# A change to a kernel

A Trainium2 kernel in Tile. Each change is traced through the code before it is run; then its result is given, and at the end why.

## The inputs

From the reference program:

~~~python
kernel_name = 'mk_gnn_preln_d1_gnn_r8_e1dc40'
_drawn_inputs = setup_inputs
def setup_inputs(seed: int=0):
    np.random.seed(seed)
    _w = jnp.asarray
    def _rec_inputs():
        import jax
        import jax.numpy as jnp
        _gk = jax.random.key(seed)
        x = -0.000202 + 1 * jax.random.normal(jax.random.fold_in(_gk, 1), (12500, 128), jnp.float32)
        src = jax.random.randint(jax.random.fold_in(_gk, 2), (200000,), 0, 12500, jnp.int32)
        dst = jax.random.randint(jax.random.fold_in(_gk, 3), (200000,), 0, 12500, jnp.int32)
        _o = jnp.argsort(dst, stable=True)
        src = src[_o]
        dst = dst[_o]
        edge_attr_128 = -8.16379e-05 + 0.999858 * jax.random.normal(jax.random.fold_in(_gk, 12), (200000, 128), jnp.float32)
        edge_weight = jax.random.uniform(jax.random.fold_in(_gk, 13), (200000,), jnp.float32, 0.0, 0.999998)
        return (x, src, dst, edge_attr_128, edge_weight)
    x, src, dst, edge_attr_128, edge_weight = _rec_inputs()
    def _L0_gnn_setup():
        import jax, jax.numpy as jnp
        import numpy as np
        N_NODES = 6250
        N_EDGES = 100000
        D = 128
        EPS = 1e-12
        key = jax.random.key(seed)
        ks = jax.random.split(key, 12)
        s = 1.0 / np.sqrt(D)
        return {'node_features': jax.random.normal(ks[0], (N_NODES, D), jnp.float32), 'edge_features': jax.random.normal(ks[1], (N_EDGES, D), jnp.float32), 'src': jax.random.randint(ks[2], (N_EDGES,), 0, N_NODES, jnp.int32), 'dst': jax.random.randint(ks[3], (N_EDGES,), 0, N_NODES, jnp.int32), 'edge_weight_raw': jax.random.uniform(ks[4], (N_EDGES,), jnp.float32), 'W_pool': jax.random.normal(ks[5], (D, D), jnp.float32) * s, 'b_pool': jnp.zeros((D,), jnp.float32), 'W1_self': jax.random.normal(ks[6], (D, D), jnp.float32) * s, 'W1_neigh': jax.random.normal(ks[7], (D, D), jnp.float32) * s, 'b1': jnp.zeros((D,), jnp.float32), 'W2_self': jax.random.normal(ks[8], (D, D), jnp.float32) * s, 'W2_neigh': jax.random.normal(ks[9], (D, D), jnp.float32) * s, 'b2': jnp.zeros((D,), jnp.float32)}
    _L0_gnn_all = _L0_gnn_setup()
    _L0_gnn_in = {k: v for k, v in _L0_gnn_all.items() if k in ('W_pool', 'b_pool', 'W1_self', 'W1_neigh', 'b1', 'W2_self', 'W2_neigh', 'b2')}
    del _L0_gnn_all
    return {'x': x, 'src': src, 'dst': dst, 'edge_attr_128': edge_attr_128, 'edge_weight': edge_weight, 'L0_gnn_W_pool': _L0_gnn_in['W_pool'], 'L0_gnn_b_pool': _L0_gnn_in['b_pool'], 'L0_gnn_W1_self': _L0_gnn_in['W1_self'], 'L0_gnn_W1_neigh': _L0_gnn_in['W1_neigh'], 'L0_gnn_b1': _L0_gnn_in['b1'], 'L0_gnn_W2_self': _L0_gnn_in['W2_self'], 'L0_gnn_W2_neigh': _L0_gnn_in['W2_neigh'], 'L0_gnn_b2': _L0_gnn_in['b2']}
def setup_inputs(seed=0):
    import zlib
    import numpy as np
    out = dict(_drawn_inputs(seed))
    spreads = {'L0_gnn_b_pool': (0.0, 0.8), 'L0_gnn_b1': (0.0, 0.8), 'L0_gnn_b2': (0.0, 0.1)}
    factors = {'edge_weight': 8.0, 'L0_gnn_W_pool': 8.0, 'L0_gnn_W1_neigh': 8.0, 'L0_gnn_W2_neigh': 8.0}
    for name, (base, spread) in spreads.items():
        noise = np.random.default_rng([zlib.crc32(name.encode()), seed]).standard_normal(out[name].shape)
        drawn = base * np.exp(spread * noise) if base else spread * noise
        out[name] = jnp.asarray(drawn.astype(out[name].dtype))
    for name, factor in factors.items():
        out[name] = (out[name] * factor).astype(out[name].dtype)
    return out
~~~

## The kernel

This version passes the check below. Parts that the changes do not touch are left out, as marked.

~~~python
from contextlib import ExitStack
import concourse.bass as bass
import concourse.tile as tile
from concourse import mybir
from concourse._compat import with_exitstack
F32 = mybir.dt.float32
BF16 = mybir.dt.bfloat16
I16 = mybir.dt.int16
I32 = mybir.dt.int32
U8 = mybir.dt.uint8
AF = mybir.ActivationFunctionType
OP = mybir.AluOpType
AX = mybir.AxisListType
PSUM = bass.MemoryType.PSUM
DRAM = bass.MemoryType.DRAM
P = 128
D = 128
G = 512
Q = 4
LW = 48
LAG = 4
NEG = -3.0e38
# ... lines 23 to 28 left out
FIRST = 17
RING = 8
LATE = 4
EARLY = 3
WIDE = 18
LESS = 3 * WIDE
MID = 14
LEAST = LESS + 4 * MID
TABLES_AT = (8320, 58688)
BURST = 16
HIGH = 1.0e30
KEPT = 4
# ... lines 41 to 43 left out
ADDED = PART_AT[-1] + PART
# ... lines 45 to 47 left out
def gnn_kernel(ctx, tc, x, src, dst, ew, w_pool, b_pool, w1s, w1n, b1, w2s, w2n, b2, out):
    nc = tc.nc
    N = x.shape[0]
    E = src.shape[0]
    HI = -(-N // P)
    NP = HI * P
    NF = N // P
    GF, TAIL = divmod(E, G)
    NG = GF + 1
    NT = -(-NG // P)
    RHO = N * G / E
    assert GF > LESS and NT == 4 and TAIL > 0 and TAIL % Q == 0 and E % SLOW_B == 0 and D == x.shape[1]
    const = ctx.enter_context(tc.tile_pool(name="const", bufs=1))
# ... lines 61 to 67 stand in the diff
    h0T, h1T = (a[:, :NP].rearrange("p (t n) -> p t n", n=P) for a in (one_way, other_way))
    agg1, agg2 = other_way, one_way
    turned_to = {"1s": one_way[:, :NP], "2s": other_way[:, :NP]}
# ... lines 71 to 76 stand in the diff
    bases = const.tile([1, NT * P], I32)
    unfit = const.tile([1, 1], I32)
    W = {name: const.tile([P, D], F32, name=f"w_{name}") for name in ("pool", "1s", "1n", "2s", "2n")}
    bp_all, b1_all, b2_all = (const.tile([P, D], F32, name=f"b_{i}") for i in range(3))
    ident = const.tile([P, P], F32)
    cols = const.tile([P, 2, LW], F32)
    both = ExitStack()
    rp = both.enter_context(tc.tile_pool(name="rows", bufs=1))
    gp = both.enter_context(tc.tile_pool(name="eg", bufs=1))
    prep = ExitStack()
    wk = prep.enter_context(tc.tile_pool(name="n0", bufs=2))
    ps = prep.enter_context(tc.tile_pool(name="n0p", bufs=2, space=PSUM))
    prep.enter_context(tc.manual_schedule())
    def node_groups():
        for t0 in range(0, HI, Q):
            yield t0, min(Q, HI - t0)
# ... lines 93 to 105 left out
    mid = ring[:RING] + ring[RING + 2:RING + 4] + ring[-NT:]
    assert len(ring) == WIDE and len(mid) == MID and FIRST < WIDE
    def buffer(g, wide):
        if not wide:
            return full[g % len(full)]
        if WIDE <= g < WIDE + 3:
            k = g - WIDE
            return (work(f"f{k}").rearrange("p (q d) -> p q d", d=D) if k < 2 else ewT[:, 1])
        h = g if g < WIDE else g - 3
        if h < LESS:
            return ring[h % WIDE]
        return mid[(h - LESS) % MID] if h < LEAST else full[(h - LEAST) % len(full)]
    dr = rp.tile([P, NT, G + 2], I32)
    er = rp.tile([P, NT, G], F32)
    sr = w2T.bitcast(I32).rearrange("p t q n -> p t (q n)")
    nc.vector.memset(sr[:, NT - 1, :], 0)
# ... lines 122 to 141 stand in the diff
    def runs(a, t0, n, q):
        return a[t0 * P:(t0 + n) * P, :].rearrange("(b p q) d -> p b (q d)", p=P, q=q)
    def in_runs(a, q):
        return a.rearrange("p (b q) d -> p b (q d)", q=q)
    def strided(a, t, n):
        t0 = t - t % n
        return a[:, t0 * P:(t0 + n) * P].rearrange("d (p q) -> d q p", q=n)[:, t % n, :]
    def load_x(t0, n):
        n = min(n, HI - t0)
# ... lines 151 to 166 left out
    bp_col = rp.tile([P, 1], F32)
# ... lines 168 to 175 left out
        for tl, b in ((b1_all, b1), (b2_all, b2)):
# ... lines 177 to 187 left out
    nc.gpsimd.iota(cols[:, 1, :], pattern=[[1, LW]], base=1, channel_multiplier=0,
                   allow_small_or_imprecise_dtypes=True)
    need = rp.tile([P, NT], F32)
    nc.gpsimd.iota(need, pattern=[[P, NT]], base=-LAG, channel_multiplier=1,
                   allow_small_or_imprecise_dtypes=True)
    nc.gpsimd.memset(agg1[:, NP:], 0.0)
    nc.vector.tensor_scalar(ident, diff, 0.0, None, op0=OP.is_equal)
    shift = {}
    for name, at in (("up", 1), ("up_wrap", 1 - P), ("down", -1), ("down_wrap", P - 1)):
        shift[name] = rp.tile([P, P], F32, name=f"shift_{name}")
        nc.vector.tensor_scalar(shift[name], diff, float(at), None, op0=OP.is_equal)
    nc.vector.tensor_scalar(need, need, RHO, None, op0=OP.mult)
    late_nodes = rp.tile([P, LATE], F32)
    nc.gpsimd.iota(late_nodes, pattern=[[P, LATE]], base=(HI - LATE) * P, channel_multiplier=1,
                   allow_small_or_imprecise_dtypes=True)
# ... lines 203 to 209 stand in the diff
    nc.vector.memset(ones_r, 1.0)
    def work(name, n=G, dtype=F32):
        return rp.tile([P, n], dtype, name=f"r_{name}")
    def columns(get, f, n):
        pt = get()
        for j in range(n):
            nc.tensor.transpose(pt[:, j, :], f[:, j * P:(j + 1) * P], ident)
        return pt[:, :n, :]
    def carried(get, a, t, near, wrap, step):
        pe = get()[:, 0, 0:1]
        nc.tensor.matmul(pe, shift[near], a[:, t + 1:t + 2], start=True, stop=False)
        nc.tensor.matmul(pe, shift[wrap], a[:, t + 1 + step:t + 2 + step], start=False, stop=True)
        return pe
    def backwards(a):
        return bass.AP(tensor=a.tensor, offset=a.offset + G - 1, ap=[list(a.ap[0]), [-1, G]])
    def pairs(a):
        return a.rearrange("p (c two) -> p c two", two=2)
    def beside(get, f):
# ... lines 228 to 235 stand in the diff
        nc.vector.tensor_copy(begin, cur[:, 0:1])
        less = work("real", 1)
        nc.vector.tensor_scalar(less, begin, 1.0, None, op0=OP.subtract)
        pn = beside(get, cur)
# ... lines 240 to 248 stand in the diff
        yield
        loc = work("f1")
        nc.vector.scalar_tensor_tensor(loc, pn, less, last, op0=OP.subtract, op1=OP.mult)
        yield
        pe = get()[0:1, 0, :]
        nc.tensor.matmul(pe, begin, ident, start=True, stop=True)
        yield
        nc.vector.tensor_copy(bases[0:1, t * P:(t + 1) * P], pe)
        pt = columns(get, er[:, t, :], Q)
        yield
        nc.scalar.activation(ewT[:, t], pt, AF.Copy)
        yield
        pw = beside(get, er[:, t, :])
        yield
        nc.vector.tensor_tensor_scan(pw, goes, pw, 0.0, op0=OP.mult, op1=OP.add)
        nc.vector.tensor_copy(sums[:, t + 1:t + 2], pw[:, G - 1:G])
        yield
        pe = carried(get, sums, t, "up", "up_wrap", -1)
        yield
        first = work("first", 1)
        nc.vector.tensor_copy(first, pe)
        yield
        pw = beside(get, er[:, t, :])
        yield
        nc.vector.tensor_tensor_scan(pw, goes, pw, first, op0=OP.mult, op1=OP.add)
        yield
        nc.vector.tensor_tensor(er[:, t, :], pw, last, OP.mult)
# ... lines 276 to 284 stand in the diff
        nc.vector.reciprocal(inv[:, :G // 4], inv[:, :G // 4])
        yield
        nc.scalar.activation(lastT[:, t], pt, AF.Copy)
        yield
        nc.vector.reciprocal(inv[:, G // 4:], inv[:, G // 4:])
        pt = columns(get, inv, Q // 2)
        yield
        nc.scalar.activation(invT[:, t], pt, AF.Copy)
    def edges2(get, t):
        before, cur, behind = (dr[:, t, i:i + G] for i in range(3))
        begin = work("first", 1)
        nc.vector.tensor_copy(begin, cur[:, 0:1])
        pn = beside(get, cur)
        yield
        goes = work("goes", dtype=BF16)
        nc.vector.tensor_tensor(goes, pn, before, OP.is_equal)
        yield
        last = work("last", dtype=BF16)
        nc.vector.tensor_tensor(last, pn, behind, OP.not_equal)
        yield
        loc = work("f1")
        nc.vector.tensor_scalar(loc, pn, begin, None, op0=OP.subtract)
        yield
        pt = columns(get, loc, Q)
# ... lines 309 to 313 left out
        nc.vector.tensor_tensor_scan(pc, goes, pc, 0.0, op0=OP.mult, op1=OP.add)
# ... lines 315 to 323 left out
        nc.vector.tensor_tensor_scan(pc, goes, pc, first, op0=OP.mult, op1=OP.add)
        yield
        fw = work("f0")
        nc.vector.scalar_tensor_tensor(fw, er[:, t, :], TINY, pc, op0=OP.max, op1=OP.mult)
        yield
        pr = get().rearrange("p q n -> p (q n)")
# ... lines 330 to 333 left out
    def edges3(get, t):
        cur, behind = (dr[:, t, i:i + G] for i in (1, 2))
        pn = beside(get, cur)
# ... lines 337 to 357 left out
        pt = columns(get, bw, Q)
        yield
        nc.vector.tensor_tensor(w2T[:, t], pt, ewT[:, t], OP.mult)
    def fitness(get, t):
        before, cur, behind = (dr[:, t, i:i + G] for i in range(3))
        begin = work("first", 1)
        nc.vector.tensor_copy(begin, cur[:, 0:1])
        pn = beside(get, cur)
        yield
        wrong = work("goes", dtype=BF16)
# ... lines 368 to 371 left out
        loc = work("f1")
        nc.vector.tensor_scalar(loc, pn, float(N - 1), begin, op0=OP.min, op1=OP.subtract)
        last = work("last", dtype=BF16)
# ... lines 375 to 377 left out
        for j, at in enumerate(PART_AT):
# ... lines 379 to 383 left out
        for j, at in enumerate(PART_AT):
            c = slice(j * P, (j + 1) * P)
            nc.vector.tensor_scalar(wrong[:, c], pn[:, c], begin, float(at), op0=OP.subtract, op1=OP.is_lt)
        yield
        early = work("early", 1)
        nc.vector.tensor_reduce(early, wrong, axis=AX.X, op=OP.max)
        yield
        one = work("one", 1)
        nc.vector.tensor_tensor(one, before[:, 0:1], behind[:, G - 1:G], OP.is_equal)
        real = work("real", 1)
        nc.vector.tensor_scalar(real, begin, float(PAST), None, op0=OP.is_lt)
        nc.vector.tensor_tensor(bad[:, t, 2:3], one, real, OP.mult)
        nc.vector.tensor_tensor(bad[:, t, 7:8], early, real, OP.mult)
        nc.vector.tensor_tensor(bad[:, t, 3:4], begin, need[:, t:t + 1], OP.is_lt)
        yield
        after = work("after", 1)
        nc.vector.tensor_scalar(after, behind[:, G - 1:G], float(N), begin, op0=OP.min, op1=OP.subtract)
        nc.vector.tensor_scalar(bad[:, t, 5:6], after, float(LW), None, op0=OP.is_gt)
# ... lines 402 to 410 stand in the diff
        pu = get()[0:1, 0, 0:1]
        nc.tensor.matmul(pu, all_bad, ones_f, start=True, stop=True)
        yield
        nc.vector.tensor_copy(unfit, pu)
    ones_f = rp.tile([P, 1], F32)
    nc.vector.memset(ones_f, 1.0)
    bias_kept = rp.tile([P, D], BF16)
    listed = rp.tile([P, P], I32)
    picked = rp.tile([P, 2, P], F32)
    eps = rp.tile([P, 1], F32)
    nc.vector.memset(eps, LN_EPS)
    def pq():
# ... lines 423 to 453 stand in the diff
        mv = rp.tile([P, Q, 2], F32, name="raw_mv", bufs=3)
        for q in range(Q):
            st = rp.tile([P, 6], F32, name="raw_st", bufs=2)
            nc.vector.bn_stats(st, gts[r][:, q, :])
            nc.vector.bn_aggr(mv[:, q, :], st)
        rstd = rp.tile([P, Q], F32, name="raw_rstd", bufs=3)
        nc.scalar.activation(rstd, mv[:, :, 1], AF.Sqrt, bias=eps)
        raws[r] = mv, rstd
    def raw_scale(r):
        mv, rstd = raws[r]
        nc.vector.reciprocal(rstd, rstd)
        off = rp.tile([P, Q], F32, name="raw_off", bufs=3)
        nc.vector.scalar_tensor_tensor(off, mv[:, :, 0], -1.0, rstd, op0=OP.mult, op1=OP.mult)
        raws[r] = off, rstd
    def raw_norm(r):
        off, rstd = raws.pop(r)
        for q in range(Q):
            nc.scalar.activation(gts[r][:, q, :], gts[r][:, q, :], AF.Relu, bias=off[:, q:q + 1],
                                 scale=rstd[:, q:q + 1])
    def raw_columns(get, r):
        pt = raws[r] = get()
        for q in range(Q):
            nc.tensor.transpose(pt[:, q, :], gts[r][:, q, :], ident)
    def raw_back(r):
# ... lines 478 to 485 stand in the diff
    groups = list(node_groups())
    offs, rstds, pts, pfs = ({} for _ in range(4))
    raw_chunks = [(r, j) for r in range(FIRST) for j in range(Q)]
    def split_bias():
        hi, mid = (wk.tile([P, D], BF16, name=f"b_{k}", bufs=1) for k in ("hi", "mid"))
        low, acc = (wk.tile([P, D], F32, name=f"b_{k}", bufs=1) for k in ("low", "acc"))
        nc.vector.tensor_copy(hi, bp_all)
        nc.vector.tensor_tensor(low, bp_all, hi, OP.subtract)
        nc.vector.tensor_copy(mid, low)
        nc.vector.tensor_tensor(low, low, mid, OP.subtract)
        nc.vector.tensor_scalar(acc, hi, ident[:, 0:1], None, op0=OP.mult)
        for k, part in ((1, mid), (2, low)):
            nc.vector.scalar_tensor_tensor(acc, part, ident[:, k:k + 1], acc, op0=OP.mult, op1=OP.add)
        rows = wk.tile([P, Q, D], BF16, name="b_rows", bufs=1)
# ... lines 500 to 515 stand in the diff
        t0, n = groups[g]
        pf = pfs.pop(g)
        fr = wk.tile([P, Q, D], F32, name="fr", bufs=3)
        if on_scalar:
            nc.scalar.activation(fr[:, :n, :], pf[:, :n, :], AF.Relu)
        else:
            nc.vector.tensor_scalar(fr[:, :n, :], pf[:, :n, :], 0.0, None, op0=OP.max)
        nc.sync.dma_start(runs(feat_d, t0, n, n), in_runs(fr[:, :n, :], n))
    for i in range(len(groups) + 3):
        at = [groups[i - k] if 0 <= i - k < len(groups) else None for k in range(3)]
        if at[1]:
            t0, n = at[1]
            rstd = rstds.pop(i - 1)
            nc.vector.reciprocal(rstd, rstd)
            off = wk.tile([P, Q], F32, name="off")
            nc.vector.tensor_tensor(off, offs.pop(i - 1), rstd, OP.mult)
            xn = wk.tile([P, Q, D], F32, name="xn")
            pt = pts[i - 1] = ps.tile([P, Q, P], F32, name="pt")
            for q in range(n):
                nc.scalar.activation(xn[:, q, :], xs[:, t0 + q, :], AF.Relu, bias=off[:, q:q + 1],
                                     scale=rstd[:, q:q + 1])
# ... lines 537 to 541 left out
        if at[0]:
# ... lines 543 to 551 left out
            nc.scalar.activation(rstd, mv[:, :, 1], AF.Sqrt, bias=eps)
            offs[i] = ps.tile([P, Q], F32, name="neg")
            nc.vector.tensor_scalar(offs[i], mv[:, :, 0], -1.0, None, op0=OP.mult)
        if at[2]:
            t0, n = at[2]
            rows = one_way[:, t0 * P:(t0 + n) * P].rearrange("d (p q) -> d q p", q=n)
            nc.scalar.activation(rows if n == Q else h0T[:, t0:t0 + n, :], pts.pop(i - 2)[:, :n, :], AF.Copy)
            pf = pfs[i - 2] = ps.tile([P, Q, D], F32, name="pf")
            nc.tensor.matmul(pf[:, :n, :], ones_r[0:3, :P], bias_rows[0:3, :n, :], start=True, stop=False)
            for q in range(n):
# ... lines 562 to 568 stand in the diff
        if i == 1:
            bias_rows = split_bias()
        if i < 2 or 5 <= i < 7 or 9 <= i < 21:
            next(source_steps, None)
        if i == 15:
            nc.vector.memset(agg1[:, :LW], 0.0)
        while raw_chunks and 1 <= i <= 17:
            r, j = raw_chunks[0]
            if r >= WIDE - NT and i < 15 or r > WIDE - 3 and i < 17 or i < 9 and len(raw_chunks) <= Q * FIRST - 3 * i:
                break
# ... lines 579 to 587 stand in the diff
            raw_scale(0)
            raw_norm(0)
            raw_columns(pq, 0)
# ... lines 591 to 597 stand in the diff
            raw_stats(k)
    for steps in (first_edges, rest, source_steps):
        for _ in steps:
# ... lines 601 to 618 stand in the diff
            self.engine, self.copy, self.ahead_of = engine, copy, ahead_of
            self.table, self.layer, self.at = table.bitcast(U8), layer, TABLES_AT[layer]
            self.lists, self.slot, self.j = lists, slot, j
            self.place, self.held, self.plan = {}, {}, {}
            self.order, self.ready, self.pending = [], set(), None
            while (g := first + int(len(self.place) * every)) < end:
                part = len(self.place) * every % 1 if even else 0
                self.place[g] = len(self.place) % 2
                begin = g - int(every) - lead
                steps = P // BURST
                assert begin >= 3
                for turn, step in ((begin - 2, self.load), *((g + k, step) for k, step in after)):
                    self.plan.setdefault(turn, []).append((step, g, 0))
                for k in range(steps):
                    turn = begin + int(k * every / steps + part)
                    self.plan.setdefault(turn, []).append((self.fetch, g, k * BURST))
# ... lines 635 to 637 left out
        def column(self, at):
            at = at.with_bounds(min_val=self.at, max_val=self.at + 4 * (N - 1), guaranteed_mod_val=0, out_of_modulus=4)
            return self.table[:, bass.ds(at - self.at, 4)].bitcast(F32)
        def load(self, g, _):
            row = self.layer * NT * P + g
# ... lines 643 to 694 left out
        nc.vector.tensor_reduce(signs, spare, axis=AX.X, op=OP.add)
# ... lines 696 to 699 left out
    def turns(wide, behind, least=0):
# ... lines 701 to 708 left out
    held = {}
# ... lines 710 to 718 left out
    own = {}
    def linear(ps, t, n, nT, self_w, neigh_w, bias=None):
        po = own.pop(t, None)
        if po is None:
            po = ps.tile([P, D], F32, name="pn")
# ... lines 724 to 726 left out
        nc.tensor.matmul(po, nT, W[neigh_w], start=False, stop=True)
# ... lines 728 to 731 left out
    def nodes1(wk, ps, t, nT, store=True):
# ... lines 733 to 758 left out
        ph = ps.tile([P, P], F32, name="pn")
# ... lines 760 to 770 left out
    def nodes2(wk, ps, t, n, nT, xr):
        po = linear(ps, t, n, nT, "2s", "2n", b2_all)
        yield
        (q, p, view), = rows_of(out, t, 1)
        if t % n == 0:
            together["o"] = wk.tile([P, n, D], F32, name=f"o{n}", bufs=2)
        all_o = together["o"]
        o, xr = all_o[:p, t % n, :], xr[:p, t % n, :]
        nc.vector.scalar_tensor_tensor(o, po[:p, :], 0.0, xr, op0=OP.max, op1=OP.add)
        if n == 1:
            nc.sync.dma_start(view, all_o[:p])
        elif t % n == n - 1:
            nc.sync.dma_start(runs(out, t + 1 - n, n, n), in_runs(all_o, n))
    def stages(steps):
        for _ in steps:
# ... lines 786 to 800 stand in the diff
                (0, mybir.EngineType.DVE, two_by_two, 1, 18, FIRST + 16),
                (1, mybir.EngineType.Activation, one_by_one, 3, 14, FIRST + 12)):
            def rows_of_chunk(g, j=j):
                return buffer(g, True)[:, j, :]
            def slot(g, k=k, rows_of_chunk=rows_of_chunk):
                return rows_of_chunk(g) if k else picked[:, bycol[0].place[g], :]
            def multiplied(g, _, k=k, slot=slot):
                product = products[g, k] = ps.tile([P, D], F32, name="pn")
                nc.tensor.matmul(product, (ones_r if k else minus_plus)[0:3, :P], bias_kept[0:3, :], start=True, stop=False)
                nc.tensor.matmul(product, slot(g), W["pool"], start=False, stop=True)
            def cut(g, _, k=k, rows_of_chunk=rows_of_chunk):
                nc.scalar.activation(rows_of_chunk(g), products.pop((g, k)), AF.Relu,
                                     **({} if k else {"scale": signs}))
            bycol.append(Columns(engine, copy, k == 0, one_way, 0, lists_of(k), slot,
                                 ((-2, multiplied), (-1, cut)), 2, j, every, first, NG - 1))
            bycol[k].multiplied, bycol[k].cut = multiplied, cut
# ... lines 817 to 823 stand in the diff
                st = nodes1(wk, ps, n, strided(agg1, n, wide1(n)))
                next(st)
                busy[i + 1, 1] = st
        def due(k):
            return i - k if 0 <= i - k < NG else None
        def window_copy(g):
            if g is not None:
                at = window_at(mybir.EngineType.Activation, g).with_bounds(
                    min_val=first_of(g), max_val=N - 1, guaranteed_mod_val=0, out_of_modulus=1)
                nc.scalar.activation(agg1[:, bass.ds(at, LW)], pas.pop(g), AF.Copy)
        def node_stage(k):
            if (i, k) in busy:
                st = busy.pop((i, k))
# ... lines 837 to 839 left out
        def pq():
            return ps.tile([P, Q, P], F32, name="pq", bufs=1)
        def pn():
            return ps.tile([P, Q, P], F32, name="pn")
        keep_rows(2, keep_tile())
        carry = NEG
        for i in range(max(turn) + 6):
            if i == FIRST:
                sign_tiles(picked[:, 0, :])
            if i == NG - 8:
                h_late = work("f0")
                early = [er[:, e].rearrange("p (q d) -> p q d", d=D) for e in range(EARLY)]
                nc.vector.memset(er[:, :EARLY], 0.0)
            if i >= NG:
                window_copy(due(5))
            node_stage(5)
            if i % KEPT == 0 and i and i + 2 < NG:
# ... lines 857 to 869 stand in the diff
                    raw_scale(i + 2)
# ... lines 871 to 923 stand in the diff
            if i < NG - 2:
# ... lines 925 to 956 stand in the diff
            for c in bycol:
                c.turn(i, c.load, c.fetch)
            for c in bycol:
                c.turn(i, c.multiplied)
        assert not busy
# ... lines 962 to 968 stand in the diff
        hit, iota = place[:, 0], place[:, 1]
        flip = ps.tile([P, 2, P], F32, bufs=1)
        for j, at in enumerate(PART_AT):
            nc.vector.tensor_copy(iota[:, j, :], cols[:, 0, at:at + PART])
        bycol = []
        for k, engine, copy, j, every, first in (
                (0, mybir.EngineType.DVE, two_by_two, 1, 8, 17),
                (1, mybir.EngineType.Activation, one_by_one, 2, 10, 18)):
            def slot(g, j=j):
                return buffer(g, False)[:, j, :]
            def turned(g, _, k=k, slot=slot):
                nc.tensor.transpose(flip[:, k], slot(g), ident)
            def back(g, _, k=k, slot=slot):
                by_scalar(slot(g), flip[:, k], **({} if k else {"scale": signs}))
            bycol.append(Columns(engine, copy, False if k else None, other_way, 1, lists_of(k), slot,
                                 ((-2, turned), (0, back)), 4, j, every, first, NG - 5, True))
            bycol[k].turned, bycol[k].back = turned, back
        nc.vector.memset(agg2, 0.0)
        ss, pas, xrs = ({} for _ in range(3))
        def places(g):
            t, r, _, _ = edges_of(g)
            nc.vector.tensor_tensor(hit, iota, locT[:, t, :, r:r + 1].to_broadcast([P, Q, PART]), OP.is_equal)
        def weighted(g):
            t, r, _, _ = edges_of(g)
            ss[g] = wk.tile([P, Q, PART], F32, name="s")
            nc.vector.tensor_tensor(ss[g], hit, w2T[:, t, :, r:r + 1].to_broadcast([P, Q, PART]), OP.mult)
        def window_product(g):
            chunks = edges_of(g)[3]
            pas[g] = ps.tile([P, ADDED], F32, name="pa", bufs=3)
            gt, s = gts.pop(g), ss.pop(g)
# ... lines 999 to 1005 left out
        for e in range(EARLY):
            sbs.append(wk.tile([P, G], I32, name=f"sb{e}", bufs=1))
            nc.sync.dma_start(sbs[e], src[None, e * G:(e + 1) * G].to_broadcast([P, G]))
        def early_groups():
            for e in range(EARLY):
# ... lines 1011 to 1025 left out
                gts[e] = early[e]
                window_product(e)
                yield
                _, at = nc.values_load_multi_w_load_instructions(
                    bases[0:1, e:e + 1], [mybir.EngineType.DVE], min_val=0, max_val=N - 1,
                    skip_runtime_bounds_check_because="destinations of edges are nodes, as the gathers have it")
                window_add(e, at[0])
                yield
        turn = turns(wide2, 3, 2 * EARLY * (Q + 6))
        late = None
        first_groups = early_groups()
        for i in range(max(turn) + 2):
# ... lines 1038 to 1044 stand in the diff
            if EARLY <= i < NG:
                weighted(i)
            if i + 4 in turn:
                n = turn[i + 4]
                if n % wide2(n) == 0:
                    xr = x_rows(wk, n, wide2(n), 2)
                xrs[n] = xr
            if late is not None:
                stages(late)
                late = None
            bycol[0].ahead()
            bycol[0].fetch_one(i)
            if i in turn:
                n = turn[i]
                late = nodes2(wk, ps, n, wide2(n), strided(agg2, n, wide2(n)), xrs.pop(n))
# ... lines 1060 to 1065 left out
            if i == NG - 1:
                for n in (HI - 2, HI - 1):
                    own[n] = flip[:, 0] if n % 2 else ps.tile([P, Q, D], F32, name="pl", bufs=1)[:, 0]
# ... lines 1069 to 1095 left out
    with tc.If(flag > 0):
        with tc.tile_pool(name="gt", bufs=1) as tp, tc.tile_pool(name="gw", bufs=2) as wk, \
                tc.tile_pool(name="gp", bufs=2, space=PSUM) as ps:
            acc, flat = other_way[:, :NP], one_way[:, :NP]
# ... lines 1100 to 1120 left out
            bp_col = tp.tile([P, 1], F32)
            nc.sync.dma_start(bp_col, b_pool[:, None])
            for t in range(HI):
# ... lines 1124 to 1135 left out
                pt = ps.tile([P, P], F32)
                nc.tensor.transpose(pt, xr, ident)
                nc.scalar.activation(h0T[:, t, :], pt, AF.Relu)
            for t0, n in node_groups():
                pf = ps.tile([P, Q * P], F32)
# ... lines 1141 to 1158 left out
            def add(s, d, w):
# ... lines 1160 to 1166 left out
def build(inputs):
# ... lines 1168 to 1172 left out
    for name in _INS:
        a = np.ascontiguousarray(inputs[name])
        arrays[f"in_{name}"] = a
        args.append(nc.dram_tensor(f"in_{name}", a.shape, mybir.dt.from_np(a.dtype),
                                   kind="ExternalInput").ap())
    args.append(nc.dram_tensor("out", inputs["x"].shape, F32, kind="ExternalOutput").ap())
# ... lines 1179 to 1185 left out
~~~

## The check

Each version is built for the chip and then run in the instruction-level simulator with its race detector on. The run must end, and the outputs must be finite and agree with the reference within bounds. A version can fail by a data race, a semaphore race, a deadlock, NaN or inf, wrong values, a read of memory that it has not written, or a refusal by the build. The simulator fills memory that was never written with NaN and refuses most reads of bytes that still belong to an earlier tile. Tile gives a tile its slot at its first write; tiles of one tag take their slots in the order in which the code first writes them, while other ready work may be reordered; a deadlock over slots is found when the kernel is built.

## Change 1, to the kernel above

~~~diff
--- before.py
+++ after.py
@@ -61,7 +61,7 @@
     dram = ctx.enter_context(tc.tile_pool(name="dram", bufs=1, space=DRAM))
     feat_d = dram.tile([NP, D], F32, name="feat_d")
     h_d = dram.tile([NP, D], F32, name="h_d")
-    keep_d = dram.tile([NT * P, G], BF16, name="keep_d")
+    keep_d = dram.tile([NT * P, 2 * P], BF16, name="keep_d")
     s_d = dram.tile([2, NP], F32, name="s_d")
     at_d = dram.tile([2 * NT * P, G], I32, name="at_d")
     one_way, other_way = (const.tile([P, NP + LW], F32, name=f"way_{i}") for i in range(2))
@@ -71,6 +71,8 @@
     srcT = const.tile([P, NT, Q, P], I32)
     ewT = const.tile([P, NT, Q, P], F32)
     w2T = const.tile([P, NT, Q, P], F32)
+    lane_w = [const.tile([P, 2 * Q - 1, P], F32, name="lane_w0")]
+    later_src = ewT.bitcast(I32)
     locT = const.tile([P, NT, Q, P], BF16)
     lastT = const.tile([P, NT, Q // 2, P], F32)
     invT = const.tile([P, NT, Q // 2, P], F32)
@@ -122,20 +124,21 @@
     nc.vector.memset(dr[:, NT - 1, :], PAST)
     nc.vector.memset(dr[0:1, 0, 0:1], -1)
     nc.vector.memset(er[:, NT - 1, :], 0.0)
-    def load_edges(eng, a, tl, lead, t):
+    def load_edges(eng, a, tl, lead, t, to=None):
+        to = t if to is None else to
         o, k, row = t * P * G, min(P, GF - t * P), 0
         if lead and t == 0:
-            eng.dma_start(tl[0:1, 0, 1:], a[None, 0:G + 1])
+            eng.dma_start(tl[0:1, to, 1:], a[None, 0:G + 1])
             row, o, k = 1, G, k - 1
         for n in (k // 16 * 16, k % 16):
             if n > 0:
                 eng.dma_start(
-                    tl[row:row + n, t, :],
+                    tl[row:row + n, to, :],
                     bass.AP(tensor=a.tensor, offset=a.offset + o - lead, ap=[[G, n], [1, G + 2 * lead]]))
             o, row = o + n * G, row + n
         if t == NT - 1:
             r = GF % P
-            eng.dma_start(tl[r:r + 1, t, :TAIL + lead], a[None, E - TAIL - lead:E])
+            eng.dma_start(tl[r:r + 1, to, :TAIL + lead], a[None, E - TAIL - lead:E])
     xs = agg1[:, :NP].rearrange("p (t d) -> p t d", d=D)
     if NF < HI:
         nc.vector.memset(xs[:, NF:, :], 0.0)
@@ -203,7 +206,7 @@
     sums = rp.tile([P, NT + 2], F32)
     counts = rp.tile([P, NT + 2], F32)
     heads = rp.tile([P, NT + 2], F32)
-    bad = rp.tile([P, NT, 8], F32)
+    bad = rp.tile([P, NT, 9], F32)
     for tl in (sums, counts, heads):
         nc.vector.memset(tl, 0.0)
     ones_r = rp.tile([P, G], BF16)
@@ -228,8 +231,11 @@
         pt = get().rearrange("p q n -> p (q n)")
         nc.scalar.activation(pt, f, AF.Copy)
         return pt
-    def at_pairs(out, f, op):
-        nc.vector.tensor_reduce(out, pairs(f), axis=AX.X, op=op)
+    def lanes(a):
+        return a.rearrange("p (l q) -> p q l", q=Q)
+    def at_pieces(out, f, op):
+        nc.vector.tensor_reduce(out[:, :P], f.rearrange("p (l q) -> p l q", q=Q)[:, :, :Q - 1], axis=AX.X, op=op)
+        nc.vector.tensor_copy(out[:, P:], lanes(f)[:, Q - 1, :])
     def edges1(get, t):
         before, cur, behind = (dr[:, t, i:i + G] for i in range(3))
         begin = work("first", 1)
@@ -240,9 +246,33 @@
         yield
         goes = work("goes", dtype=BF16)
         nc.vector.tensor_tensor(goes, pn, before, OP.is_equal)
-        keep = work("keep", dtype=BF16)
-        nc.vector.tensor_scalar(keep, goes, 1.0, -NEG, op0=OP.subtract, op1=OP.mult)
+        pos = work("pos", dtype=BF16).rearrange("p (q l) -> p q l", q=Q)
+        nc.vector.memset(pos[:, 0, :], 1.0)
+        nc.vector.tensor_copy(pos[:, 1, :], lanes(goes)[:, 1, :])
+        nc.vector.tensor_tensor(pos[:, 2, :], pos[:, 1, :], lanes(goes)[:, 2, :], OP.mult)
+        yield
+        nc.vector.tensor_tensor(pos[:, 3, :], pos[:, 2, :], lanes(goes)[:, 3, :], OP.mult)
+        keep = work("keep", 2 * P, BF16)
+        for k, flags in enumerate((lanes(goes)[:, 0, :], pos[:, 3, :])):
+            nc.vector.tensor_scalar(pairs(keep)[:, :, k], flags, 1.0, -NEG, op0=OP.subtract, op1=OP.mult)
         nc.sync.dma_start(keep_d[t * P:(t + 1) * P, :], keep)
+        yield
+        flat = work("f0")
+        fw = flat.rearrange("p (q l) -> p q l", q=Q)
+        nc.vector.tensor_tensor(fw, lanes(er[:, t, :]), pos, OP.mult)
+        pt = columns(get, flat, Q)
+        yield
+        nc.scalar.activation(lane_w[t][:, :Q, :], pt, AF.Copy)
+        rest_w = work("f1").rearrange("p (q l) -> p q l", q=Q)
+        nc.vector.tensor_tensor(rest_w[:, :2, :], lanes(er[:, t, :])[:, 1:3, :], fw[:, 1:3, :], OP.subtract)
+        nc.vector.tensor_copy(rest_w[:, 2, :], lanes(er[:, t, :])[:, 3, :])
+        yield
+        pt = columns(get, rest_w.rearrange("p q l -> p (q l)"), Q - 1)
+        yield
+        nc.scalar.activation(lane_w[t][:, Q:, :], pt, AF.Copy)
+        least = work("least", 1)
+        nc.vector.tensor_reduce(least, er[:, t, :], axis=AX.X, op=OP.min)
+        nc.vector.tensor_scalar(bad[:, t, 8:9], least, 0.0, None, op0=OP.is_lt)
         yield
         last = work("last", dtype=BF16)
         nc.vector.tensor_tensor(last, pn, behind, OP.not_equal)
@@ -276,9 +306,9 @@
         yield
         fw = work("f0")
         two, inv = fw[:, :G // 2], fw[:, G // 2:]
-        at_pairs(two, loc, OP.max)
-        yield
-        at_pairs(inv, er[:, t, :], OP.add)
+        at_pieces(two, loc, OP.max)
+        yield
+        at_pieces(inv, er[:, t, :], OP.add)
         pt = columns(get, two, Q // 2)
         yield
         nc.vector.tensor_scalar(inv, inv, TINY, None, op0=OP.max)
@@ -402,9 +432,24 @@
         nc.vector.tensor_tensor(after, begin, before[:, 0:1], OP.subtract)
         nc.vector.tensor_scalar(bad[:, t, 6:7], after, float(LW), None, op0=OP.is_gt)
         yield
-        at_pairs(loc[:, :G // 2], last, OP.min)
-        yield
-        nc.vector.tensor_reduce(bad[:, t, 4:5], loc[:, :G // 2], axis=AX.X, op=OP.max)
+        nc.vector.tensor_reduce(loc[:, :P], last.rearrange("p (l q) -> p l q", q=Q)[:, :, :Q - 1], axis=AX.X,
+                                op=OP.add)
+        yield
+        nc.vector.tensor_scalar(wrong[:, :P], loc[:, :P], 1.5, None, op0=OP.is_gt)
+        nc.vector.tensor_reduce(bad[:, t, 4:5], wrong[:, :P], axis=AX.X, op=OP.max)
+    def edges4(get, t):
+        again = work("f0").bitcast(I32)
+        if t == NT - 1:
+            nc.vector.memset(again, 0)
+        load_edges(nc.sync, src, again[:, None, :], 0, t, 0)
+        yield
+        yield
+        f = work("f1")
+        nc.vector.tensor_copy(f, again)
+        yield
+        pt = columns(get, f, Q)
+        yield
+        nc.scalar.activation(later_src[:, t], pt, AF.Copy)
     def verdict(get):
         all_bad = work("first", 1)
         nc.vector.tensor_reduce(all_bad, bad, axis=AX.XY, op=OP.max)
@@ -423,31 +468,40 @@
         return ps.tile([P, Q, P], F32, name="pq")
     def sources():
         for t in range(NT):
-            f = wk.tile([P, G], F32, name="sf")
-            nc.vector.tensor_copy(f, sr[:, t, :])
+            f = wk.tile([P, G], F32, name="sf", bufs=1)
+            nc.vector.tensor_copy(f.rearrange("p (q l) -> p q l", q=Q), lanes(sr[:, t, :]))
             pt = columns(pq, f, Q)
             yield
             nc.scalar.activation(srcT[:, t], pt, AF.Copy)
             for layer, (size, at) in enumerate(((4, TABLES_AT[0]), (4, TABLES_AT[1]))):
                 row = (layer * NT + t) * P
                 place = wk.tile([P, G], I32, name="sa")
-                nc.vector.tensor_scalar(place, sr[:, t, :], float(size), float(at), op0=OP.mult, op1=OP.add)
+                laid, order = ((place, sr[:, t, :]) if layer else
+                               (place.rearrange("p (q l) -> p q l", q=Q), lanes(sr[:, t, :])))
+                nc.vector.tensor_scalar(laid, order, float(size), float(at), op0=OP.mult, op1=OP.add)
                 nc.sync.dma_start(at_d[row:row + P, :], place)
                 yield
             yield
     def edges_of(g):
         ne = G if g < GF else TAIL
         return *divmod(g, P), ne, [(j, min(P, ne - j * P)) for j in range(-(-ne // P))]
+    def lanes_of(g):
+        t, r, ne, _ = edges_of(g)
+        return t, r, ne // Q
     def gather(gt, table_d, g, only=None, last=None, besides=()):
         t, r, ne, chunks = edges_of(g)
+        listed_src = later_src
+        if table_d is not later_table:
+            listed_src, chunks = srcT, [(j, ne // Q) for j in range(Q)]
         limit = {} if last is None else dict(bounds_check=last, oob_is_err=False)
         for j, k in chunks if only is None else chunks[only:only + 1]:
             if any(c.j == j and c.takes(g) for c in besides):
                 continue
             nc.gpsimd.indirect_dma_start(
-                out=gt[:k, j, :], out_offset=None, in_=table_d[:, :],
-                in_offset=bass.IndirectOffsetOnAxis(ap=srcT[:k, t, j, r:r + 1], axis=0), **limit)
+                out=gt[:k, j, :], out_offset=None, in_=(h_d[:last + 1] if last is not None else table_d)[:, :],
+                in_offset=bass.IndirectOffsetOnAxis(ap=listed_src[:k, t, j, r:r + 1], axis=0), **limit)
         return gt
+    later_table = h_d
     gts = {}
     raws = {}
     def raw_stats(r):
@@ -478,8 +532,12 @@
         nc.scalar.activation(gts[r], raws.pop(r), AF.Copy)
     def raw_product(get, r):
         pf = raws[r] = get()
-        nc.tensor.matmul(pf.rearrange("p q n -> p (q n)"), W["pool"],
-                         gts[r].rearrange("p q n -> p (q n)"), start=True, stop=True)
+        nc.tensor.matmul(pf, ones_r[0:3, :P], bias_kept[0:3, None, :].to_broadcast([3, Q, D]), start=True,
+                         stop=False)
+        for q in range(Q):
+            nc.tensor.matmul(pf[:, q, :], gts[r][:, q, :], W["pool"], start=False, stop=q == Q - 1)
+    def raw_rows(r):
+        nc.scalar.activation(gts[r], raws.pop(r), AF.Relu)
     first_edges = edges1(pq, 0)
     source_steps = sources()
     rest = load_rest()
@@ -500,16 +558,12 @@
         nc.vector.tensor_copy(rows, acc[:, None, :].to_broadcast([P, Q, D]))
         nc.vector.tensor_copy(bias_kept, acc)
         return rows
-    ws, kts = {}, {}
-    def weight_rows(g, w):
-        n = edges_of(g)[2]
-        ws[g] = w
-        nc.sync.dma_start(w[:, :n], ew[None, g * G:g * G + n].to_broadcast([P, n]))
+    kts = {}
     def keep_rows(g, kt):
         n = min(kt.shape[1], NG - g)
         rows = keep_d[g:g + n, :]
         nc.sync.dma_start(kt[:, :n, :], bass.AP(tensor=rows.tensor, offset=rows.offset,
-                                                ap=[[0, P], [G, n], [1, G]]))
+                                                ap=[[0, P], [2 * P, n], [1, 2 * P]]))
         for k in range(n):
             kts[g + k] = kt[:, k, :]
     def clip(g, on_scalar):
@@ -562,7 +616,7 @@
                 nc.tensor.matmul(pf[:, q, :], rows[:, q, :], W["pool"], start=False, stop=q == n - 1)
         if len(groups) - 2 <= i - 3 < len(groups):
             clip(i - 3, i % 4 == 3)
-        if 2 <= i < 22:
+        for _ in range((2 <= i < 24) + (10 <= i < 22)):
             next(first_edges, None)
         if i >= 6:
             next(rest, None)
@@ -579,9 +633,7 @@
             gts[r] = gather(buffer(r, True), x, r, only=j)
             raw_chunks.pop(0)
         if i == len(groups) - 1:
-            w_first, kt_first = (rp.tile([P, G], F32, name=f"r_f{k}") for k in range(2))
-            kt_first = kt_first.bitcast(BF16).rearrange("p (two n) -> p two n", two=2)
-            weight_rows(0, w_first)
+            kt_first = work("f0").bitcast(BF16)[:, :G].rearrange("p (two n) -> p two n", two=2)
             keep_rows(0, kt_first)
         k = i - len(groups)
         if k == 1:
@@ -591,7 +643,7 @@
         if k == 2:
             raw_back(0)
             raw_product(pq, 0)
-            nc.scalar.activation(gts[0], raws.pop(0), AF.Relu, bias=bp_col)
+            raw_rows(0)
             raw_scale(1)
             raw_norm(1)
         if 0 <= k < 3:
@@ -601,18 +653,19 @@
             pass
     prep.close()
     def background():
-        for t in range(1, NT):
-            yield P * t - 2 * KEPT, edges1, t
+        yield FIRST, P - 2 * KEPT, edges1, 1
         for t in range(NT):
-            yield NG, edges2, t
+            yield FIRST, NG, fitness, t
+        yield LEAST + 5, NG, edges2, 0
+        for t in range(2, NT):
+            yield P * (t - 1), P * t - 2 * KEPT, edges1, t
+            yield P * (t - 1), NG, edges2, t - 1
+        yield FIRST, NG, edges2, NT - 1
         for t in reversed(range(NT)):
-            yield NG, edges3, t
+            yield FIRST, NG, edges3, t
         for t in range(NT):
-            yield NG, fitness, t
-        yield NG, lambda get, t: verdict(get), 0
-    def pairs_of(g):
-        t, r, ne, _ = edges_of(g)
-        return t, r, ne, [(j, min(P, ne // 2 - j * P)) for j in range(-(-ne // (2 * P)))]
+            yield FIRST, NG, edges4, t
+        yield FIRST, NG, lambda get, t: verdict(get), 0
     class Columns:
         def __init__(self, engine, copy, ahead_of, table, layer, lists, slot, after, lead, j, every, first, end,
                      even=False):
@@ -786,15 +839,20 @@
             pass
     with tc.manual_schedule(), tc.tile_pool(name="ew", bufs=3) as wk, \
             tc.tile_pool(name="ep", bufs=3, space=PSUM) as ps:
-        jobs = [(due, job(lambda: ps.tile([P, Q, P], F32, name="pq", bufs=1), t)) for due, job, t in background()]
+        lane_w.append(wk.tile([P, 2 * Q - 1, P], F32, name="lane_w1", bufs=1))
+        lane_w += lane_w
+        jobs = [(begin, due, job(lambda: ps.tile([P, Q, P], F32, name="pq", bufs=1), t))
+                for begin, due, job, t in background()]
         def side_step():
             while jobs:
-                due, steps = jobs[0]
+                begin, due, steps = jobs[0]
+                if i < begin:
+                    break
                 if next(steps, jobs) is jobs:
                     jobs.pop(0)
                 elif i < due:
                     break
-        pms, scs, sels, prs, rws, pas = ({} for _ in range(6))
+        pieces, pms, scs, sels, prs, rws, pas = ({} for _ in range(7))
         products = {}
         bycol = []
         for k, engine, copy, j, every, first in (
@@ -817,7 +875,7 @@
         turn = turns(wide1, 6)
         busy = {}
         def keep_tile():
-            return wk.tile([P, KEPT, G], BF16, name="kt", bufs=2)
+            return wk.tile([P, KEPT, 2 * P], BF16, name="kt", bufs=2)
         def begin_node():
             if i in turn:
                 n = turn[i]
@@ -857,13 +915,9 @@
                 keep_rows(i + 2, keep_tile())
             if FIRST <= i < NG:
                 gts[i] = gather(buffer(i, True), feat_d, i, besides=bycol)
-            if i + 1 < NG:
-                weight_rows(i + 1, wk.tile([P, G], F32, name="gs"))
-            if i < NG:
-                pms[i] = ps.tile([P, G], F32, name="pm", bufs=2)
             if i < FIRST:
                 if i > 0:
-                    nc.scalar.activation(pms[i], raws.pop(i).rearrange("p q n -> p (q n)"), AF.Relu, bias=bp_col)
+                    raw_rows(i)
                 if i + 1 < FIRST:
                     raw_columns(pn, i + 1)
                 if i + 2 < FIRST:
@@ -871,53 +925,41 @@
                     raw_norm(i + 2)
                 if i + 1 < FIRST:
                     raw_back(i + 1)
-            elif i < NG:
-                gt = gts.pop(i)
-                for j, k in edges_of(i)[3]:
-                    nc.tensor.transpose(pms[i][:, j * P:j * P + k], gt[:k, j, :], ident[:k, :k])
             if NG - 2 <= i < NG:
                 window_copy(due(5))
             g = due(3)
             if g is not None:
-                t, r, ne, chunks = pairs_of(g)
-                rws[g] = wk.tile([P, Q // 2, D], F32, name="rows", bufs=2)
+                t, r, k = lanes_of(g)
+                rws[g] = wk.tile([P, 2, D], F32, name="rows", bufs=2)
                 pr = prs.pop(g)
-                for j, k in (((slice(0, Q // 2), P),) if ne == G else chunks):
-                    nc.scalar.activation(rws[g][:k, j, :], pr[:k, j, :], AF.Copy)
+                for c in range(2):
+                    nc.scalar.activation(rws[g][:k, c, :], pr[:k, c, :], AF.Copy, scale=invT[:k, t, c, r:r + 1])
             g = due(1)
             if g is not None:
-                ne = edges_of(g)[2]
-                kt, pm = kts.pop(g), pms.pop(g)
-                nc.vector.tensor_tensor_scan(pm[:, :ne], kt[:, :ne], pm[:, :ne], carry,
+                t, r, k = lanes_of(g)
+                sc = scs[g] = wk.tile([P, 2 * P], F32, name="sc", bufs=3)
+                nc.vector.tensor_tensor_scan(sc[:, :2 * k], kts.pop(g)[:, :2 * k], pms.pop(g)[:, :2 * k], carry,
                                              op0=OP.add, op1=OP.max)
+                carry = sc[:, 2 * k - 1:2 * k]
                 bycol[0].ahead()
-            picks = []
-            if due(3) is not None:
-                t, r, _, chunks = pairs_of(due(3))
-                sel = sels[due(3)] = wk.tile([P, Q // 2, LW], F32, name="sel")
-                picks = [(sel[:k, j, :], k, t, j, r) for j, k in chunks]
-            def pick():
-                if picks:
-                    part, k, t, j, r = picks.pop(0)
-                    nc.vector.tensor_scalar(part, cols[:k, 1, :], lastT[:k, t, j, r:r + 1],
-                                            invT[:k, t, j, r:r + 1], op0=OP.is_equal, op1=OP.mult)
-            pick()
+            g = due(3)
             if g is not None:
-                if g + 1 < NG:
-                    carry = wk.tile([P, 1], F32, name="carry")
-                    nc.vector.tensor_copy(carry, pm[:, ne - 1:ne])
-                sc = scs[g] = wk.tile([P, G // 2], F32, name="sc", bufs=2)
-                two = pm[:, :ne].rearrange("p (c two) -> p c two", two=2)
-                new = kt[:, :ne].bitcast(I16).rearrange("p (c two) -> p c two", two=2)
-                nc.vector.tensor_copy(sc[:, :ne // 2], two[:, :, 1])
-            pick()
-            if g is not None:
-                nc.vector.copy_predicated(sc[:, :ne // 2], new[:, :, 1], two[:, :, 0])
+                t, r, k = lanes_of(g)
+                sel = sels[g] = wk.tile([P, 2, LW], F32, name="sel")
+                nc.vector.tensor_tensor(sel[:k], cols[:k, 1:2, :].to_broadcast([k, 2, LW]),
+                                        lastT[:k, t, :, r:r + 1].to_broadcast([k, 2, LW]), OP.is_equal)
             if i < NG:
-                n = edges_of(i)[2]
-                rows = pms[i] if i else gts[i].rearrange("p q n -> p (q n)")
-                nc.vector.tensor_tensor(pms[i][:, :n], rows[:, :n], ws.pop(i)[:, :n], OP.mult)
-                gts.pop(i, None)
+                t, r, k = lanes_of(i)
+                gt = gts.pop(i)
+                ab = pieces[i] = wk.tile([P, 2, P], F32, name="ab", bufs=2)
+                started = [False, False]
+                for c, j, piece in ((0, 0, 0), (4, 1, 1), (1, 1, 0), (5, 2, 1), (2, 2, 0), (6, 3, 1), (3, 3, 0)):
+                    to, w = ab[:k, piece, :], lane_w[t][:k, c, r:r + 1]
+                    if started[piece]:
+                        nc.vector.scalar_tensor_tensor(to, gt[:k, j, :], w, to, op0=OP.mult, op1=OP.max)
+                    else:
+                        nc.vector.tensor_scalar(to, gt[:k, j, :], w, None, op0=OP.mult)
+                    started[piece] = True
             node_stage(1)
             node_stage(3)
             node_stage(4)
@@ -925,32 +967,37 @@
                 begin_node()
             g = due(2)
             if g is not None:
-                prs[g] = ps.tile([P, Q // 2, D], F32, name="pr", bufs=2)
-                sc = scs.pop(g)
-                for j, k in pairs_of(g)[3]:
-                    nc.tensor.transpose(prs[g][:k, j, :], sc[:, j * P:j * P + k], ident)
+                prs[g] = ps.tile([P, 2, D], F32, name="pr", bufs=2)
+                sc, k = scs.pop(g), lanes_of(g)[2]
+                for c in range(2):
+                    nc.tensor.transpose(prs[g][:k, c, :], pairs(sc)[:, :k, c], ident)
             if i < NG - 2:
                 window_copy(due(5))
             g = due(4)
             if g is not None:
-                chunks = pairs_of(g)[3]
+                k = lanes_of(g)[2]
                 pas[g] = ps.tile([P, D], F32, name="pn")[:, :LW]
                 rows, sel = rws.pop(g), sels.pop(g)
-                for j, k in chunks:
-                    nc.tensor.matmul(pas[g], rows[:k, j, :], sel[:k, j, :], start=j == 0,
-                                     stop=j == len(chunks) - 1)
+                for c in range(2):
+                    nc.tensor.matmul(pas[g], rows[:k, c, :], sel[:k, c, :], start=c == 0, stop=c == 1)
             if i >= NG - 2:
                 begin_node()
             n = HI - 2 + i - NG
             if n in (HI - 2, HI - 1) and turn.get(i + 5) == n:
-                own[n] = ps.tile([P, G], F32, name="pm", bufs=2)[:, :D]
+                own[n] = ps.tile([P, 2 * P], F32, name="pm", bufs=2)[:, :D]
                 linear_own(own[n], n, "1s")
             node_stage(2)
+            if i < NG:
+                k = lanes_of(i)[2]
+                pm = pms[i] = ps.tile([P, 2 * P], F32, name="pm", bufs=2)
+                ab = pieces.pop(i)
+                for c in range(2):
+                    nc.tensor.transpose(pairs(pm)[:, :k, c], ab[:k, c, :], ident[:k, :k])
             if i + 1 < FIRST:
                 raw_product(pq, i + 1)
             if i + 3 < FIRST:
                 raw_stats(i + 3)
-            if i >= FIRST and i % 3:
+            if i >= FIRST:
                 side_step()
             for c in bycol:
                 c.turn(i, c.cut)
@@ -962,7 +1009,7 @@
         i = NG
         side_step()
         for e in range(EARLY):
-            gather(early[e], h_d[:(HI - LATE) * P], e, last=(HI - LATE) * P - 1)
+            gather(early[e], later_table, e, last=(HI - LATE) * P - 1)
     with tc.manual_schedule(), tc.tile_pool(name="ew2", bufs=3) as wk, \
             tc.tile_pool(name="ep2", bufs=2, space=PSUM) as ps:
         place = ps.tile([P, 2, Q, PART], F32, bufs=1)
@@ -1038,7 +1085,7 @@
             for c in bycol:
                 c.turn(i, c.load)
             if EARLY <= i < NG:
-                gts[i] = gather(buffer(i, False), h_d, i, besides=bycol)
+                gts[i] = gather(buffer(i, False), later_table, i, besides=bycol)
                 places(i)
             bycol[0].ahead()
             bycol[0].fetch_one(i)
~~~

### Trace

1. The hunks in order.
 - `keep_d` narrows to [512, 256] BF16. `lane_w` starts with one const tile, and `later_src` is a view of `ewT`.
 - `load_edges` gains `to`. `bad` grows to 9 columns. `at_pairs` becomes `at_pieces`.
 - `edges1` gains `pos`, `keep` of 256, and two transposes through `get()` into `lane_w[t]`, using tags f0, f1 and pq.
 - `fitness` changes its column 4. `edges4` refills `later_src`.
 - `sources`, `gather`, `raw_product` and `raw_rows` move to a lane order. The prep loop steps `first_edges` more often. `kt_first` takes tag f0.
 - `background` gets begin values. `lane_w` gets a second tile, and then all four entries.
 - The main loop drops the weight rows, builds `ab` on DVE and transposes it into `pm`. The scan goes to `sc` in SBUF.
 - The later gathers use `later_table`.

2. `lane_w` rotation. After `lane_w += lane_w` the list is w0, w1, w0, w1. `edges1` of t=2 begins at i=128 at the earliest and writes w0, whose readers are groups 0 to 127. `edges1` of t=3 begins at 256 and writes w1, read by groups 128 to 255. The begin values close this one.

3. Yields of `edges1`, counted from the printed text:
 - 1: `pn`
 - 2: `goes` and `pos`
 - 3: `keep`
 - 4: `flat` and its columns
 - 5: lane weights and `rest_w`
 - 6: columns of `rest_w`
 - 7: second copy and `least`
 - 8: `last`
 - 9: `loc`
 - then on to 24.

 The generator needs 25 calls. The prep loop offers 22 + 12 = 34. Calls at i=2..9 make 8, and with two per trip from i=10 the 25th falls at i=18. `kt_first` takes f0 at i=24, after that, so f0 is free there.

4. Does prep have enough PSUM slots for the new `get()` calls? There `pq()` is `ps.tile([P, Q, P], F32, name="pq")` in a pool with `bufs=2`. `pn` holds one slot from call 1 (i=2) to call 9 (i=10), because `last` and `loc` read it. The columns of `flat` take the other at i=5 and are copied at i=6; those of `rest_w` take it at i=7 and are copied at i=8. `sources` steps at i=0, 1, 5, 6, 9, and so on. Up to i=10 its transposes fall at i=0 (copied at 1) and at i=9 (copied at 10), outside the spans of `flat` and `rest_w`. So prep runs for t=0: `pn` and one more tile fit in two slots.

5. The same generator for t=1 runs in the main loop. Its `get` is `lambda: ps.tile([P, Q, P], F32, name="pq", bufs=1)`, so the tag has one slot. The main loop's own `def pq()` has the same name and `bufs=1`. Which tiles of the tag live together in `edges1`?
 - `pn = beside(get, cur)` is pq tile A. `beside` ends `pt = get()...; nc.scalar.activation(pt, f, AF.Copy); return pt`, so A is the PSUM tile itself.
 - `pt = columns(get, flat, Q)` is tile B.
 - `pt = columns(get, rest_w..., Q - 1)` is tile C.
 - Then `nc.vector.tensor_tensor(last, pn, behind, OP.not_equal)` and `nc.vector.scalar_tensor_tensor(loc, pn, less, last, ...)` still read A. No second `pn = beside(get, cur)` stands between; the diff shows lines 240 to 248 in full.

6. Could B be written while A is live? B's first write is a transpose on TensorE, and it needs the only slot, which is released after A's last reader, `loc`. Could `loc` be done earlier, by reordering? `loc = work("f1")` has tag f1 in `rows` with `bufs=1`, and `rest_w = work("f1")` precedes it in that tag. So `loc` gets f1 only after `rest_w` is released, that is, after the transposes into C. C needs the pq slot after B, and B after A. The cycle is: `loc` waits for the transposes of `rest_w`, these for tile B's turn, B for A's release, and A for `loc`. It needs no particular order of the queues.

7. With the code order of `tc.manual_schedule()` there is a second knot. `side_step` runs from i=17: call 1 at 17, call 4 (B) at 20. B's transposes stand on TensorE ahead of group 21's `pm` transposes, and the scan on DVE at i=22 needs those. `last` and `loc` stand on DVE at i=24 and 25, behind that scan. The code order of `tc.manual_schedule()` holds on TensorE too, so the later transposes cannot pass the blocked one. The wait closes on itself here too.

8. Did the earlier version hold two pq tiles? Before the change the first `get()` after `pn` was `pe = get()[0:1, 0, :]`, which follows the yield after `loc`, so A was released by then. The three transposed pieces placed before `last` are what is new.

9. Remaining places, briefly.
 - `pm` is [P, 256] F32, 1 KiB, one bank, 2 bufs. With pn 3, pr 2 and pq 1 that makes 8 banks, so the space holds exactly and leaves no room for a second pq.
 - `pairs(pm)[:, :k, c]` are fp32 transposes with a step of 2, legal in 4-byte words; each transpose clears bits only, and nothing accumulates across c.
 - The scan's `carry` reads a `sc` tile with bufs=3 one group later, which is still live.
 - `gather` with `last` cuts `h_d[:last + 1]`, matching the old early call; `later_src` is complete after `edges4`, ahead of the early gathers at i=NG.
 - `scale=invT[...]` is a [P,1] operand of ScalarE, legal.
 - `lane_w` adds 2 × 3.5 KiB; `wk` loses the `gs` tiles (3 × 2 KiB) and other tiles shrink. The total cannot be formed.

10. Weighing. A wrong value or race in the lane order would need a run, and none follows from the printed lines. The single pq slot against a `pn` still to be read is certain on every schedule, and it is met when slots are assigned in the main phase at `edges1` of t=1, before any simulation. The forecast is a deadlock over slots found by the build.

Verdict before the run: it deadlocks (chance of passing: 5 in 100).

### Result

The version deadlocked.

~~~text
DeadlockException: Deadlock detected!
Tile pq_3209 (needed by I-3210, InstMatmult from kernel.py::219) is waiting for a slot of tag 'pq' (without tag= or offset=, a tile's tag is its name) of pool 'ep' (bufs=1); all of that tag's slots are held by pq_2929.
Tile kt_3552 (needed by I-3553, InstDMACopy from kernel.py::565) is waiting for a slot of tag 'kt' (without tag= or offset=, a tile's tag is its name) of pool 'ew' (bufs=2); all of that tag's slots are held by kt_2769, kt_3127.
If the tiles on a line above must be live at the same time, raise bufs= for their tag or give some of them another tag.
  line 1231, in kernel: nc, arrays = build(inputs)
  line 1226, in build: with tile.TileContext(nc) as tc:
~~~

## Trying a fix

Steps 5 and 6 found it: `pq_2929` is likely `pn` of `edges1` for t=1, and `pq_3209`, wanted by I-3210 in `columns`, is `flat`'s transposes. Tag `pq` has `bufs=1` in `ep`. The `kt_3552` line follows. `pn` must be rebuilt after the pieces.

~~~diff
--- before.py
+++ after.py
@@ -271,4 +271,5 @@
         yield
         nc.scalar.activation(lane_w[t][:, Q:, :], pt, AF.Copy)
+        pn = beside(get, cur)
         least = work("least", 1)
         nc.vector.tensor_reduce(least, er[:, t, :], axis=AX.X, op=OP.min)
~~~

The first `pn` now ends at `goes`, so both transposed pieces and the second `pn` take the single slot in turn, and `loc` gets f1 after `rest_w`. No yield is added, so the deadlines hold, and prep still needs at most two slots. PSUM stays at 8 banks. What remains is a second fault in the later jobs or in lines left out, such as f0 shared with `h_late`; a pass is likely. Chance of passing: 80 in 100.

The patched version passed the check.

The run confirms that the added `pn = beside(get, cur)` ends the deadlock, and that no second fault follows it in the simulator; the patched version was not run on a chip. The patch cures the fault and keeps every line of the change. Its price is one more ScalarE copy of `cur` into PSUM in each `edges1` job. The change's other hunks were not tested alone.

## Why change 1 failed

The rule, from the message and the code, is that a tag's only slot is not free until its tile's last reader has run. With `bufs=1`, a request for another tile of the tag may stand before a reader of the old tile only if that reader can run without waiting for the request, be it directly, through another tag's slot or through the order of a queue. Before the change, `last` and `loc` had read `pn` before the next `get()`, so one slot was enough.

On a chip. The build stops while the instructions are being ordered, so no program exists and nothing reaches a chip.

The trace in hindsight. The forecast was right. Steps 5 and 6 decided it: the one `pq` slot, and `pn` read by `last` and `loc` after two more `get()` calls. Step 8 is false in "The three transposed pieces placed before `last`": two `columns` calls stand there, with 4 and 3 transposes. The counts in steps 3, 4 and 7 hold: 24 yields so 25 calls, the last at i=18; the first `pn` made at i=17, the tile for `flat` requested at i=20, `last` at 24, `loc` at 25. The patched version settles the doubts of step 9, the SBUF total among them, only as to the build and the simulator: with one line added, the rest passed.

To carry over. When new code that takes tiles of a tag is inserted between a tile of that tag and its later readers, and the tag has no slot to spare, check whether any of those readers must wait for the new tile, be it directly, through another tag's slot or through the order of a queue.
